# Full 128-row operands for the bias and edge-count matmuls, and a transpose-then-spread path for the attention normaliser

A Trainium2 kernel in raw Bass, reviewed for correctness before it was run.

## The reference

~~~python
import numpy as np
import jax
import jax.numpy as jnp
def _softmax(x, axis=-1):
    return jax.nn.softmax(x, axis=axis)
def _gelu(x):
    return jax.nn.gelu(x, approximate=True)
def _silu(x):
    return jax.nn.silu(x)
def _sigmoid(x):
    return jax.nn.sigmoid(x)
def _layernorm(x, axis=-1, eps=1e-05):
    m = jnp.mean(x, axis=axis, keepdims=True)
    v = jnp.var(x, axis=axis, keepdims=True)
    return (x - m) / jnp.sqrt(v + eps)
def _scatter_add(tgt, idx, src, axis=0):
    return tgt.at[idx].add(src)
def _segment_sum(src, seg, n):
    return jax.ops.segment_sum(src, seg, n)
kernel_name = 'mk_gnn_preln_d2_gnn_r32_8db48f'
def setup_inputs(seed: int=0):
    np.random.seed(seed)
    _w = jnp.asarray
    def _rec_inputs():
        import jax
        import jax.numpy as jnp
        _gk = jax.random.key(seed)
        x = -6.415e-05 + 1 * jax.random.normal(jax.random.fold_in(_gk, 1), (625, 512), jnp.float32)
        src = jax.random.randint(jax.random.fold_in(_gk, 2), (10000,), 0, 625, jnp.int32)
        dst = jax.random.randint(jax.random.fold_in(_gk, 3), (10000,), 0, 625, jnp.int32)
        _o = jnp.argsort(dst, stable=True)
        src = src[_o]
        dst = dst[_o]
        edge_type_3 = jax.random.randint(jax.random.fold_in(_gk, 13), (10000,), 0, 3, jnp.int32)
        node_type_3 = jax.random.randint(jax.random.fold_in(_gk, 14), (625,), 0, 3, jnp.int32)
        return (x, src, dst, edge_type_3, node_type_3)
    x, src, dst, edge_type_3, node_type_3 = _rec_inputs()
    def _L0_gnn_setup():
        import jax, jax.numpy as jnp
        import numpy as np
        N_NODES = 625
        N_EDGES = 150000
        D_IN = 512
        D_OUT = 512
        N_REL = 3
        N_NT = 3
        key = jax.random.key(seed)
        ks = jax.random.split(key, 8)
        x = jax.random.normal(ks[0], (N_NODES, D_IN), dtype=jnp.float32)
        W_rel = jax.random.normal(ks[1], (N_REL, D_IN, D_OUT), dtype=jnp.float32) * 0.02
        b_rel = jnp.zeros((N_REL, D_OUT), dtype=jnp.float32)
        W_self = jax.random.normal(ks[2], (N_NT, D_IN, D_OUT), dtype=jnp.float32) * 0.02
        b_self = jnp.zeros((N_NT, D_OUT), dtype=jnp.float32)
        edge_src = jax.random.randint(ks[3], (N_EDGES,), 0, N_NODES, dtype=jnp.int32)
        edge_dst = jax.random.randint(ks[4], (N_EDGES,), 0, N_NODES, dtype=jnp.int32)
        edge_type = jax.random.randint(ks[5], (N_EDGES,), 0, N_REL, dtype=jnp.int32)
        node_type = jax.random.randint(ks[6], (N_NODES,), 0, N_NT, dtype=jnp.int32)
        return {'x': x, 'W_rel': W_rel, 'b_rel': b_rel, 'W_self': W_self, 'b_self': b_self, 'edge_src': edge_src, 'edge_dst': edge_dst, 'edge_type': edge_type, 'node_type': node_type}
    _L0_gnn_all = _L0_gnn_setup()
    _L0_gnn_in = {k: v for k, v in _L0_gnn_all.items() if k in ('W_rel', 'b_rel', 'W_self', 'b_self')}
    del _L0_gnn_all
    def _L1_gnn_setup():
        import jax, jax.numpy as jnp
        import numpy as np
        from math import sqrt
        N = 50000
        E = 25000
        D_EMB = 512
        DK = 64
        DV = 64
        HEADS = 8
        def _attention_message(Q, K, V, senders, receivers, n_nodes):
            scale = 1.0 / sqrt(Q.shape[-1])
            scores = jnp.einsum('ehd,ehd->eh', Q[receivers], K[senders]) * scale
            smax = jax.ops.segment_max(scores, receivers, num_segments=n_nodes)
            ex = jnp.exp(scores - smax[receivers])
            denom = jax.ops.segment_sum(ex, receivers, num_segments=n_nodes)
            att = ex / denom[receivers]
            out = jax.ops.segment_sum(att[:, :, None] * V[senders], receivers, num_segments=n_nodes)
            return (out, att)
        key = jax.random.key(seed)
        k1, k2, k3, k4 = jax.random.split(key, 4)
        x = jax.random.normal(k1, (N, D_EMB), dtype=jnp.float32)
        edge_index = jax.random.randint(k2, (2, E), 0, N, dtype=jnp.int64)
        out_qkv = (2 * DK + DV) * HEADS
        W_qkv = jax.random.normal(k3, (out_qkv, D_EMB), dtype=jnp.float32) / sqrt(D_EMB)
        b_qkv = jnp.zeros((out_qkv,), dtype=jnp.float32)
        W_ff = jax.random.normal(k4, (D_EMB, DV * HEADS), dtype=jnp.float32) / sqrt(DV * HEADS)
        b_ff = jnp.zeros((D_EMB,), dtype=jnp.float32)
        return {'x': x, 'edge_index': edge_index, 'W_qkv': W_qkv, 'b_qkv': b_qkv, 'W_ff': W_ff, 'b_ff': b_ff}
    _L1_gnn_all = _L1_gnn_setup()
    _L1_gnn_in = {k: v for k, v in _L1_gnn_all.items() if k in ('W_qkv', 'b_qkv', 'W_ff', 'b_ff')}
    del _L1_gnn_all
    return {'x': x, 'src': src, 'dst': dst, 'edge_type_3': edge_type_3, 'node_type_3': node_type_3, 'L0_gnn_W_rel': _L0_gnn_in['W_rel'], 'L0_gnn_b_rel': _L0_gnn_in['b_rel'], 'L0_gnn_W_self': _L0_gnn_in['W_self'], 'L0_gnn_b_self': _L0_gnn_in['b_self'], 'L1_gnn_W_qkv': _L1_gnn_in['W_qkv'], 'L1_gnn_b_qkv': _L1_gnn_in['b_qkv'], 'L1_gnn_W_ff': _L1_gnn_in['W_ff'], 'L1_gnn_b_ff': _L1_gnn_in['b_ff']}
def reference(x, src, dst, edge_type_3, node_type_3, L0_gnn_W_rel, L0_gnn_b_rel, L0_gnn_W_self, L0_gnn_b_self, L1_gnn_W_qkv, L1_gnn_b_qkv, L1_gnn_W_ff, L1_gnn_b_ff):
    import jax
    import jax.numpy as jnp
    def _L0_gnn_ref(x, W_rel, b_rel, W_self, b_self, edge_src, edge_dst, edge_type, node_type):
        import jax, jax.numpy as jnp
        import numpy as np
        N_NODES = 625
        N_EDGES = 150000
        D_IN = 512
        D_OUT = 512
        N_REL = 3
        N_NT = 3
        xr = jnp.einsum('nd,rde->rne', x, W_rel)
        msg = xr[edge_type, edge_src] + b_rel[edge_type]
        agg = jax.ops.segment_sum(msg, edge_dst, num_segments=N_NODES)
        xs = jnp.einsum('nd,tde->tne', x, W_self)
        h_self = xs[node_type, jnp.arange(N_NODES)] + b_self[node_type]
        return jax.nn.relu(h_self + agg)
    def _L1_gnn_ref(x, edge_index, W_qkv, b_qkv, W_ff, b_ff):
        import jax, jax.numpy as jnp
        import numpy as np
        from math import sqrt
        N = 50000
        E = 25000
        D_EMB = 512
        DK = 64
        DV = 64
        HEADS = 8
        def _attention_message(Q, K, V, senders, receivers, n_nodes):
            scale = 1.0 / sqrt(Q.shape[-1])
            scores = jnp.einsum('ehd,ehd->eh', Q[receivers], K[senders]) * scale
            smax = jax.ops.segment_max(scores, receivers, num_segments=n_nodes)
            ex = jnp.exp(scores - smax[receivers])
            denom = jax.ops.segment_sum(ex, receivers, num_segments=n_nodes)
            att = ex / denom[receivers]
            out = jax.ops.segment_sum(att[:, :, None] * V[senders], receivers, num_segments=n_nodes)
            return (out, att)
        n_nodes = x.shape[0]
        qkv = x @ W_qkv.T + b_qkv
        Q, K, V = jnp.split(qkv, [DK * HEADS, 2 * DK * HEADS], axis=-1)
        Q = Q.reshape(n_nodes, HEADS, DK)
        K = K.reshape(n_nodes, HEADS, DK)
        V = V.reshape(n_nodes, HEADS, DV)
        senders, receivers = (edge_index[0], edge_index[1])
        msg, _ = _attention_message(Q, K, V, senders, receivers, n_nodes)
        out = msg.reshape(n_nodes, HEADS * DV) @ W_ff.T + b_ff
        return out
    edge_index = jnp.stack([src, dst])
    h = jnp.maximum(_layernorm(x, axis=-1), 0.0)
    x = x + _L0_gnn_ref(h, L0_gnn_W_rel, L0_gnn_b_rel, L0_gnn_W_self, L0_gnn_b_self, src, dst, edge_type_3, node_type_3)
    h = jnp.maximum(_layernorm(x, axis=-1), 0.0)
    x = x + _L1_gnn_ref(h, edge_index, L1_gnn_W_qkv, L1_gnn_b_qkv, L1_gnn_W_ff, L1_gnn_b_ff)
    return x
_drawn_inputs = setup_inputs
def setup_inputs(seed=0):
    import zlib
    import numpy as np
    out = dict(_drawn_inputs(seed))
    spreads = {'L0_gnn_b_rel': (0.0, 0.1),
     'L0_gnn_b_self': (0.0, 0.1),
     'L1_gnn_b_qkv': (0.0, 0.1),
     'L1_gnn_b_ff': (0.0, 0.1)}
    factors = {}
    for name, (base, spread) in spreads.items():
        noise = np.random.default_rng([zlib.crc32(name.encode()), seed]).standard_normal(out[name].shape)
        drawn = base * np.exp(spread * noise) if base else spread * noise
        out[name] = jnp.asarray(drawn.astype(out[name].dtype))
    for name, factor in factors.items():
        out[name] = (out[name] * factor).astype(out[name].dtype)
    return out
~~~

## The kernel before

This version passed the check below.

Parts that the change does not touch are left out, as marked.

~~~python
from contextlib import ExitStack
import concourse.bass as bass
from concourse import mybir
F32 = mybir.dt.float32
F32R = mybir.dt.float32r
F16 = mybir.dt.float16
F8 = mybir.dt.float8e4
U32 = mybir.dt.uint32
I32 = mybir.dt.int32
ALU = mybir.AluOpType
ACT = mybir.ActivationFunctionType
AX = mybir.AxisListType
P = 128
BIG = 1.0e30
EPS = 1e-5
EXACT16 = 2048
def gnn_kernel(nc, x_d, src_d, dst_d, etype_d, ntype_d, wrel_d, brel_d, wself_d, bself_d,
               wqkv_d, bqkv_d, wff_d, bff_d, out_d):
    N, D = x_d.shape
    E = src_d.shape[0]
    R = wrel_d.shape[0]
    T = wself_d.shape[0]
    DK = 64
    H = D // DK
    KD = D // P
    NT = -(-N // P)
    NP = NT * P
    LAST = N - (NT - 1) * P
    EVEN = LAST // 16 * 16
    EL = 125
    EC = E // EL
    WIN = 32
    NW = NP // WIN
    G, F = 6, 1
    PIPE_FROM, PIPE_OVER = 8, 11
    HALF = NP // 2
    NK = N + N % 2
    KEY_COLS = (HALF, NK - HALF)
    SORTED = NT + T - 1
    SP = SORTED * P
    KEYS = NT * R * WIN
    SCALE = float(DK) ** -0.5
    BG = 32
    BROWS = 2 * BG + R + T
    NS, NPR = 3, 6
    assert (N, D, E, R, T) == (625, 512, 10000, 3, 3) and EC * EL == E
    with ExitStack() as ctx:
        def sb(name, shape, dt):
            return ctx.enter_context(nc.sbuf_tensor(name, shape, dt))
        def sem(name):
            return ctx.enter_context(nc.semaphore(name))
        xs = sb("xs", [P, NT, D], F32)
        ident = sb("ident", [P, P], F32)
        ident_r = sb("ident_r", [P, P], F32R)
        ident16 = sb("ident16", [P, P], F16)
        bhl = sb("bhl", [BROWS, D], F32R)
        bv_rows = sb("bv_rows", [P, D], F32)
        bff_rows = sb("bff_rows", [P, D], F32)
        ybuf = sb("ybuf", [P, 2, D], F32)
        edges_i = sb("edges_i", [EC, 3, EL], I32)
        edge_keys = sb("edge_keys", [P, 2, 96], F32)
        ntype_i = sb("ntype_i", [NT, P], I32)
        ntype_f = sb("ntype_f", [NT, P], F32)
        type_mask = sb("type_mask", [P, NT, T], F32)
        mask6 = sb("mask6", [P, NT, BROWS], F16)
        sel6 = sb("sel6", [P, R, BROWS], F16)
        bqkv_r = sb("bqkv_r", [3 * KD, P], F32)
        bqk = sb("bqk", [P, 2 * KD], F32)
        chunk_mm = sb("chunk_mm", [EC, 2], F32)
        win_iota = sb("win_iota", [NW, 2], F32)
        c_iota = sb("c_iota", [NW, 2, EC], F32)
        cover = ybuf[0:NW, 1, 0:3 * EC].rearrange("w (k c) -> w k c", k=3)
        win_c = sb("win_c", [NW, 4], F32)
        type_base = sb("type_base", [P, T + 1], F32)
        tile_off = sb("tile_off", [1, 2, 8], F32)
# ... lines 76 to 88 left out
        Z_BYTES = 2 * KD * NP * 4
        W_BYTES = 2 * KD * D * 4
        RAW_BYTES = KD * D * 4
        ARENA = 167936 + NP * 4
        ctx.enter_context(nc.sbuf_tensor("arena", [P, ARENA // 4], F32))
# ... lines 94 to 129 left out
        tile_iota = place("tile_iota", o_r4 + 61280, [P, 8], F32)
        full = place("full", o_r4 + 61312, [P, NT], F32)
        above = place("above", o_r4 + 61344, [P, T, NT], F32)
        place_f = place("place_f", o_r4 + 61408, [P, NT, T], F32)
        place_n = place("place_n", o_r4 + 61472, [P, NT], F32)
        zero_rows = place("zero_rows", o_ss, [P, D], F32)
        mlog = place("mlog", o_r4 + 43136, [P, 2, 512], F32)
        self_sum = place("self_sum", o_ss, [P, NT, D], F32)
        in0 = place("in0", o_z0, [P, NT, D], F32)
        cnt6 = place("cnt6", o_ss + NT * D * 4, [BROWS, NP], F32R)
        wqT, wkT, wvT = (place(name, o_r4 + at * W_BYTES, [P, 2, KD, D], F32R)
                         for at, name in ((1, "wqT"), (0, "wkT"), (2, "wvT")))
        wffT = place("wffT", o_r4 + 49152, [P, 2, KD, D], F32R)
        q_st = place("q_st", o_z0, [P, H, NP], F32R)
        k_hi = place("k_hi", o_z0 + 20480, [P, H, NP], F32R)
        k_lo = place("k_lo", o_z0 + 40960, [P, H, NP], F32R)
        v_sb = place("v_sb", o_z0 + 61440, [P, NT, D], F32)
        qk_f = place("qk_f", o_ss, [P, 2, NP], F32)
        s_sb = place("s_sb", o_ss + 5120, [P, NS, NP], F32)
        p_sb = place("p_sb", o_r4, [P, NPR, NP], F32)
        pT = place("pT", o_z1, [P, NT * H, P], F32)
        msg_f = place("msg_f", o_r4 + 23040, [P, KD, P], F32)
        r_sb = place("r_sb", o_r4 + 25088, [P, KD, P], F32)
        msgT = place("msgT", o_r4 + 27136, [P, 2, 2, KD, P], F32R)
        sorted_d = nc.dram_tensor("sorted_rows", [SP, D], F32, kind="Internal").ap()
        self_d = nc.dram_tensor("self_rows", [SP, D], F32, kind="Internal").ap()
        norm_hl = place("norm_hl", o_r4 + 35328, [P, 2, H, DK], F32R)
        banks = ctx.enter_context(nc.psum_tensor("banks", [P, 8, 512], F32))
        s_fill = sem("s_fill")
        s_ident = sem("s_ident")
        s_edges = sem("s_edges")
        s_nodes = sem("s_nodes")
        s_x = sem("s_x")
        s_bias = sem("s_bias")
        s_b0 = sem("s_b0")
        s_bhi = sem("s_bhi")
# ... lines 166 to 212 left out
        s_kcl = sem("s_kcl")
        s_sc = sem("s_sc")
        s_smax = sem("s_smax")
        s_exp = sem("s_exp")
        s_tr = sem("s_tr")
        s_pta = sem("s_pta")
        s_ptd = sem("s_ptd")
        s_pv = sem("s_pv")
        s_norm = sem("s_norm")
        s_rb = sem("s_rb")
        s_rsb = sem("s_rsb")
        s_msg = sem("s_msg")
        s_mhi = sem("s_mhi")
        s_mlo = sem("s_mlo")
        s_ff = sem("s_ff")
        s_xb = sem("s_xb")
        s_fin = sem("s_fin")
        s_out = [sem("s_out0"), sem("s_out1")]
        def z_units(r):
            return [("z", r, dt, half) for dt in range(KD) for half in range(2)]
        schedule = z_units(0) + z_units(1)
        for it in range(NT):
# ... lines 235 to 249 left out
        EARLY = 6
# ... lines 251 to 262 left out
        ATTENTION = ("score", "smax", "exp", "split_q")
# ... lines 264 to 272 left out
        pipe_no = {u: n for n, u in enumerate(pipe)}
        def pipe_bank(u):
            return banks[:, 2 + pipe_no[u] % 3, :]
        act_units = [u for u in ring if u[0] in ("z", "wt", "h2T", "q", "k")]
        act_done = {u: n + 1 for n, u in enumerate(act_units)}
        m_units = [u for u in ring if u[0] == "m"]
        def m_cols(part):
            return (0, 4 * P) if part == 0 else (4 * P, P)
        TURN, PV, RB, FF, FF_STEP = 3.2, 2.8, 10.8, 2.2, 0.3
        placed = []
        for n in range(EARLY, NT * H):
            placed += [(n, "score", n), (n + 0.1, "smax", n), (n + 0.7, "exp", n)]
        turn_at = [TURN + 4 * f / NT for f in range(NT * NT * H // 4)]
        for f, at in enumerate(turn_at):
            placed += [(at, "turn", f), (at + 0.1, "fill", f)]
        pv_at = [turn_at[((2 * n + 2) * NT - 1) // 4] + PV for n in range(NT * KD)]
        placed += [(pv_at[n // 2 * 2 + 1], "pv", n) for n in range(NT * KD)]
        for it in range(NT):
            msg_at = max(pv_at[(it + 1) * KD - 1], it * H + RB) + 0.1
            placed += [((it + 1) * H, "norm", it), (it * H + RB, "rb", it)]
            if it < NT - 1:
                placed += [(msg_at, "msg", it * KD + a) for a in range(KD)]
                placed += [(msg_at + FF + FF_STEP * kt, "ff", it * KD + kt) for kt in range(KD)]
                placed.append((msg_at + FF + FF_STEP * (KD - 1) + 0.1, "out", it))
            else:
                pair_at = [max(pv_at[it * KD + a // 2 * 2 + 1], it * H + RB) + 0.1 for a in range(KD)]
                placed += [(pair_at[a], "msg", it * KD + a) for a in range(KD)]
                placed += [(pair_at[-1] + FF_STEP * kt, "ff", it * KD + kt) for kt in range(KD)]
                placed.append((pair_at[-1] + FF_STEP * KD, "out", it))
        attention = [(kind, n) for _, kind, n in sorted(placed, key=lambda step: step[0])]
        KCOPY = [(a, hh) for a in range(KD) for hh in range(2)]
        def turned_weights(g, part, kt):
            return (wqT, wkT, wvT, wffT)[g][:, part, kt, :]
        def pv_place(it, a):
            return banks[:, 4, a * P:(a + 1) * P] if it < NT - 1 else banks[:, a, 0:P]
        def split_count(n):
            return 4 * min(n, KD) + 2 * max(n - KD, 0)
        WINDOW_CHUNKS, PICK, PICKED, BOUNDS, EDGE_KEYS, MASKS, BIASES = 3, 6, 7, 10, 11, 14, 16
        BIASES_IN = 9 * 16
        FILLS = 25
        RSUMS, SSUMS = NT * (R - 1), R * (NT - 1)
        b_raw = ybuf[0:BROWS, 0, :]
        block = ctx.enter_context(nc.Block())
        @block.sync
        def _(sp):
            sp.dma_start(edges_i[:, 1, :], dst_d.rearrange("(c p) -> c p", p=EL)).then_inc(s_dst, 16)
            sp.dma_start(edges_i[:, 0, :], src_d.rearrange("(c p) -> c p", p=EL)).then_inc(s_edges, 16)
            sp.wait_ge(s_fill, 2)
            sp.dma_start(xs[:, 0:NT - 1, :], x_d[0:(NT - 1) * P, :].rearrange("(t p) d -> p t d", p=P)
                         ).then_inc(s_x, 16)
            sp.dma_start(xs[0:EVEN, NT - 1, :], x_d[(NT - 1) * P:(NT - 1) * P + EVEN, :]).then_inc(s_x, 16)
# ... lines 324 to 330 left out
            for half, (t0, t1) in enumerate(((0, 2), (2, SORTED))):
                sp.dma_start(hs[:, t0:t1, :], sorted_d[t0 * P:t1 * P, :].rearrange("(t p) d -> p t d", p=P)
                             ).then_inc(s_hs[half], 16)
            self_weights(1)
            self_weights(2)
# ... lines 336 to 351 left out
            for it in range(NT):
                rows = P if it < NT - 1 else EVEN
                sp.wait_ge(s_fin, it + 1)
                sp.dma_start(out_d[it * P:it * P + rows, :], ybuf[0:rows, it % 2, :]).then_inc(s_out[it % 2], 16)
            it = NT - 1
            sp.dma_start(out_d[it * P + EVEN:N, :], ybuf[EVEN:LAST, it % 2, :]).then_inc(s_out[it % 2], 16)
            sp.wait_ge(s_out[0], 16 * (-(-NT // 2) + 1))
            sp.wait_ge(s_out[1], 16 * (NT // 2))
        @block.gpsimd
        def _(pool):
            nc.gpsimd.memset(ntype_i[:], 0).then_inc(s_fill, 1)
            nc.gpsimd.memset(xs[:, NT - 1, :], 0.0).then_inc(s_fill, 1)
            nc.gpsimd.memset(ident[:], 0.0).then_inc(s_fill, 1)
            pool.wait_ge(s_fill, 3)
            nc.gpsimd.affine_select(out=ident[:], in_=ident[:], compare_op=ALU.not_equal, fill=1.0, base=0,
                                    pattern=[[-1, P]], channel_multiplier=1).then_inc(s_fill, 1)
            nc.gpsimd.iota(win_iota[:], [[WIN, 2]], base=0, channel_multiplier=WIN,
                           allow_small_or_imprecise_dtypes=True).then_inc(s_fill, 1)
# ... lines 370 to 378 left out
            nc.gpsimd.memset(edge_keys[:], 0.0).then_inc(s_fill, 1)
            pool.wait_ge(s_fill, 4)
            nc.gpsimd.tensor_copy(ident16[:], ident[:]).then_inc(s_fill, 1)
            nc.gpsimd.tensor_copy(ident_r[:], ident[:]).then_inc(s_ident, 1)
            nc.gpsimd.memset(zero_rows[:], 0.0).then_inc(s_fill, 1)
            nc.gpsimd.memset(ones[:], 1.0).then_inc(s_fill, 1)
            nc.gpsimd.memset(type_base[:], 0.0).then_inc(s_fill, 1)
            nc.gpsimd.iota(tile_iota[:], [[1, 8]], base=0, channel_multiplier=0,
                           allow_small_or_imprecise_dtypes=True).then_inc(s_fill, 1)
            nc.gpsimd.iota(full[:], [[P, NT]], base=0, channel_multiplier=0,
                           allow_small_or_imprecise_dtypes=True).then_inc(s_fill, 1)
            pool.wait_ge(s_fill, 17)
            nc.gpsimd.memset(full[:, 0:1], -1.0).then_inc(s_fill, 1)
            nc.gpsimd.affine_select(out=below[:], in_=ones[:], compare_op=ALU.is_gt, fill=0.0, base=0,
                                    pattern=[[1, P]], channel_multiplier=-1).then_inc(s_fill, 1)
            nc.gpsimd.memset(sel6[:], 0.0).then_inc(s_fill, 1)
            nc.gpsimd.memset(mask6[:], 0.0).then_inc(s_fill, 1)
            nc.gpsimd.memset(eps_c[:], EPS).then_inc(s_fill, 1)
            pool.wait_ge(s_fill, 20)
            for r in range(R):
                nc.gpsimd.memset(sel6[:, r, r:BROWS:BG], 1.0).then_inc(s_fill, 1)
            def weights_lo(q, kt):
                pool.wait_ge(s_whi, q + 1)
                nc.gpsimd.tensor_tensor(w_hl[q % 2][:, 1, kt], raw[q % 2][:, kt],
                                        w_hl[q % 2][:, 0, kt].bitcast(F32), ALU.subtract).then_inc(s_wlo, 1)
            pool.wait_ge(s_place, 1)
            pool.wait_ge(s_zero, 16)
            for it in range(NT):
                pool.wait_ge(s_y0, it + 1)
                nc.gpsimd.indirect_dma_start(sorted_d, bass.IndirectOffsetOnAxis(ap=place_u[:, it:it + 1], axis=0),
                                             in0[:, it, :], None).then_inc(s_scat, 16)
            for it in range(NT):
                pool.wait_ge(s_h16hi, it + 1)
                nc.gpsimd.tensor_tensor(h16[:, 1, it, :], in0[:, it, :], h16[:, 0, it, :], ALU.subtract
                                        ).then_inc(s_h16lo, 1)
            for kt in range(KD):
                weights_lo(0, kt)
            pool.wait_ge(s_kept, 16 * SORTED)
            for it in range(NT):
                nc.gpsimd.indirect_dma_start(self_sum[:, it, :], None, self_d,
# ... lines 419 to 422 left out
            for n, u in enumerate(m_units):
                _, it, part = u
                c0, cn = m_cols(part)
                pool.wait_ge(s_ln, n + 1)
                pool.wait_ge(s_ufree, number[u] + 1)
                nc.gpsimd.tensor_tensor(mask_add[:, it, c0:c0 + cn], mask_add[:, it, c0:c0 + cn],
                                        mlog[:, n % 2, 0:cn], ALU.subtract).then_inc(s_mask, 1)
            for kt in range(KD):
                weights_lo(2, kt)
            for it in range(NT):
                pool.wait_ge(s_bias, BIASES_IN)
                pool.wait_ge(s_y, it + 1)
                nc.gpsimd.tensor_tensor(xs[:, it, :], xs[:, it, :], bff_rows[:], ALU.add).then_inc(s_xb, 1)
            pool.wait_ge(s_xb, NT)
            for n, (a, hh) in enumerate(KCOPY):
                pool.wait_ge(s_qk, split_count(a + 1))
                if n:
                    pool.wait_ge(s_kcl, n)
                me, other = 64 * hh, 64 - 64 * hh
                nc.gpsimd.tensor_copy(k_lo[other:other + 64, 2 * a + hh, 0:NK],
                                      k_lo[me:me + 64, 2 * a + hh, 0:NK].bitcast(F32)).then_inc(s_kcl, 1)
            pool.wait_ge(s_kcl, len(KCOPY))
            for n in range(NT * KD):
                it, a = divmod(n, KD)
                pool.wait_ge(s_mhi, n + 1)
                nc.gpsimd.tensor_tensor(msgT[:, it % 2, 1, a], msg_f[:, a], msgT[:, it % 2, 0, a].bitcast(F32),
                                        ALU.subtract).then_inc(s_mlo, 1)
        @block.scalar
        def _(act):
            act.dma_start(edges_i[:, 2, :], etype_d.rearrange("(c p) -> c p", p=EL)).then_inc(s_edges, 16)
            act.wait_ge(s_fill, 1)
            act.dma_start(ntype_i[0:NT - 1, :], ntype_d[0:(NT - 1) * P].rearrange("(t p) -> t p", p=P)
# ... lines 455 to 459 left out
            for g in range(3):
                act.dma_start(b_raw[g * BG:g * BG + R, :], brel_d).then_inc(s_bias, 16)
                act.dma_start(b_raw[g * BG + R:g * BG + R + T, :], bself_d).then_inc(s_bias, 16)
            def weights_hi(q):
                act.wait_ge(s_raw[q % 2], 16 * (q // 2 + 1))
                if q < 2:
                    act.wait_ge(s_pipe, len(pipe))
                else:
                    act.wait_ge(s_gemm, q - 1)
# ... lines 469 to 481 left out
            act.dma_start(sorted_d.rearrange("(t p) d -> p t d", p=P),
                          zero_rows[:].unsqueeze(1).broadcast_to([P, SORTED, D])).then_inc(s_zero, 16)
            store_window(0)
            standard_deviation(0, 0, NT, 1)
# ... lines 486 to 496 left out
            def unit_part(u):
# ... lines 498 to 513 left out
                elif kind == "wt":
                    _, g, kt = u
                    if u == ("wt", 0, 0):
                        act.wait_ge(s_mask, len(m_units))
                    ins = nc.scalar.activation(turned_weights(g, 0, kt), bank(u), ACT.Copy)
                else:
# ... lines 520 to 549 left out
            for w in range(NW):
# ... lines 551 to 554 left out
                if w == 4:
                    act.wait_ge(s_bias, BIASES_IN)
                    nc.scalar.activation(bhl[:], b_raw, ACT.Copy).then_inc(s_bhi, 1)
                if 9 <= w < 9 + NT:
                    h16_hi(w - 9)
# ... lines 560 to 604 left out
            for step in attention:
# ... lines 606 to 615 left out
                elif kind == "rb":
                    act.wait_ge(s_rb, n + 1)
                    if n >= 1:
                        act.wait_ge(s_msg, KD * n)
# ... lines 620 to 628 left out
        def _(dve):
            links = [0]
            def chain(ins):
                links[0] += 1
                ins.then_inc(s_chain, 1)
                dve.wait_ge(s_chain, links[0])
            nc.vector.memset(b_raw, 0.0).then_inc(s_b0, 1)
            dve.wait_ge(s_dst, 16)
            nc.vector.tensor_reduce(chunk_mm[:, 0:1], edges_i[:, 1, :], AX.X, ALU.min).then_inc(s_keys, 1)
# ... lines 638 to 664 left out
            nc.vector.scalar_tensor_tensor(out=edges_f[:, 0, :], in0=tiles_i[:, 0, :], scalar=-float(P),
                                           in1=edges_i[:, 0, :], op0=ALU.mult, op1=ALU.add).then_inc(s_keys, 1)
            nc.vector.tensor_scalar(edges_f[:, 1, :], edges_f[:, 1, :], 1.0, None, ALU.add).then_inc(s_keys, 1)
            dve.wait_ge(s_prep, 2)
            nc.vector.tensor_tensor(pick[:], pick_iota[:],
# ... lines 670 to 749 left out
            def all_groups():
                with dve.If(widest > G):
                    dve.wait_ge(s_adj, NW)
                    for w in range(NW):
# ... lines 754 to 766 left out
                        nc.vector.tensor_tensor(
                            adjT_res[:, :, :, w * WIN:(w + 1) * WIN], counts, adjT[:, :, :, w * WIN:(w + 1) * WIN],
                            ALU.subtract, saturate=False).then_inc(s_stored, 1)
                nc.vector.engine_nop().then_inc(s_whole, 1)
            def unit_part(u):
# ... lines 772 to 776 left out
                if kind == "h2T":
                    it = u[1]
                    nc.vector.scalar_tensor_tensor(
                        out=h2T[:, 1, :, it * P:(it + 1) * P], in0=b.rearrange("p (k i) -> p k i", k=KD), scalar=0.0,
                        in1=h2T[:, 0, :, it * P:(it + 1) * P].bitcast(F32), op0=ALU.max, op1=ALU.subtract
                    ).then_inc(s_ufree, 1)
                elif kind == "cnt":
                    half = u[1]
                    cols = slice(half * HALF, (half + 1) * HALF)
                    lo_rows = slice(2 * BG, BROWS)
                    chain(nc.vector.tensor_copy(cnt6[:, cols], b[0:BROWS, 0:HALF]))
                    nc.vector.tensor_tensor(cnt6[lo_rows, cols], b[lo_rows, 0:HALF],
                                            cnt6[lo_rows, cols].bitcast(F32), ALU.subtract).then_inc(s_ufree, 1)
                elif kind == "z":
                    _, r, dt, half = u
                    cols = slice(half * HALF, (half + 1) * HALF)
                    nc.vector.tensor_tensor(zT[r % 2][:, 1, dt, cols], b[:, 0:HALF],
                                            zT[r % 2][:, 0, dt, cols].bitcast(F32), ALU.subtract
                                            ).then_inc(s_ufree, 1)
                elif kind == "wt":
                    _, g, kt = u
                    nc.vector.tensor_tensor(turned_weights(g, 1, kt), b, turned_weights(g, 0, kt).bitcast(F32),
                                            ALU.subtract).then_inc(s_ufree, 1)
                elif kind == "m":
                    _, it, part = u
# ... lines 802 to 807 left out
                    nc.vector.tensor_scalar(mask_add[:, it, c0:c0 + cn], b[:, 0:cn], 0.0, BIG,
                                            ALU.is_equal, ALU.mult).then_inc(s_ufree, 1)
                elif kind == "v":
                    jt = u[1]
                    dve.wait_ge(s_bias, BIASES_IN)
                    nc.vector.tensor_tensor(v_sb[:, jt, :], b, bv_rows[:], ALU.add).then_inc(s_ufree, 1)
                elif kind == "q":
                    nc.vector.engine_nop().then_inc(s_ufree, 1)
                else:
                    nc.vector.engine_nop().then_inc(s_ufree, 1)
                    if u[2] == 1:
                        split_k(u[1])
# ... lines 820 to 872 left out
            for w in range(NW):
# ... lines 874 to 882 left out
                if w == 10:
                    dve.wait_ge(s_bhi, 1)
                    nc.vector.tensor_tensor(bhl[BG:BG + R + T, :], b_raw[BG:BG + R + T, :],
                                            bhl[BG:BG + R + T, :].bitcast(F32), ALU.subtract).then_inc(s_blo, 1)
            all_groups()
            def relation_sum(n):
# ... lines 889 to 891 left out
                nc.vector.tensor_tensor(rel_sum[:, jt, :], adjT[:, jt, 0, :] if step == 0 else rel_sum[:, jt, :],
                                        adjT[:, jt, step + 1, :], ALU.add).then_inc(s_rsum, 1)
            def source_sum(n):
                r, step = divmod(n, NT - 1)
                if step:
                    dve.wait_ge(s_ssum, n)
                nc.vector.tensor_tensor(src_sum[:, r, :], adjT[:, 0, r, :] if step == 0 else src_sum[:, r, :],
                                        adjT[:, step + 1, r, :], ALU.add).then_inc(s_ssum, 1)
            def sums_beside(u):
                n = z_units(0).index(u) if u[1] == 0 else KD * 2 + z_units(1).index(u)
# ... lines 902 to 934 left out
            for step in attention:
# ... lines 936 to 943 left out
                                          banks[:, 5 + n % 2, :].rearrange("p (s i) -> p s i", s=4)
                                          ).then_inc(s_ptd, 1)
                elif kind == "norm":
                    dve.wait_ge(s_exp, H * (n + 1))
                    if n >= 1:
                        dve.wait_ge(s_rb, n)
                    chain(nc.vector.reciprocal(recip[:, n % 2, :], denom[:, n, :]))
                    chain(nc.vector.scalar_tensor_tensor(out=norm[:], in0=neg_max[:, n, :], scalar=BIG / 2,
                                                         in1=recip[:, n % 2, :], op0=ALU.is_lt, op1=ALU.mult))
                    spread = norm[:].unsqueeze(2).broadcast_to([P, H, DK])
                    chain(nc.vector.tensor_copy(norm_hl[:, 0], spread))
                    nc.vector.tensor_tensor(norm_hl[:, 1], spread, norm_hl[:, 0].bitcast(F32),
                                            ALU.subtract).then_inc(s_norm, 1)
                elif kind == "msg":
                    it, a = divmod(n, KD)
                    if it == NT - 1:
                        dve.wait_ge(s_pv, n + 1)
                    elif a == 0:
                        dve.wait_ge(s_pv, KD * (it + 1))
                    if a == 0:
                        dve.wait_ge(s_rsb, it + 1)
                    if it >= 1:
                        dve.wait_ge(s_mlo, n + 1 - KD)
                    nc.vector.tensor_tensor(msg_f[:, a], pv_place(it, a), r_sb[:, a],
                                            ALU.mult).then_inc(s_msg, 1)
                elif kind == "out":
                    dve.wait_ge(s_ff, n + 1)
# ... lines 971 to 976 left out
        def _(pe):
            mm = nc.tensor.matmul
            PASSES = ((0, 0), (0, 1), (1, 0))
# ... lines 980 to 986 left out
            mm(banks[0:EC, 3, 64:64 + NW], win_c[:, 2:3].broadcast_to([NW, EC]), ident[0:NW, 0:NW], start=True,
               stop=True, skip_group_check=True).then_inc(s_prep, 1)
            pe.wait_ge(s_keys, PICK)
            for k in range(2):
# ... lines 991 to 1006 left out
            def first_chunks(w):
                if w >= 2:
                    pe.wait_ge(s_adj, w - 1)
                for k in range(G):
                    pe.wait_ge(s_hot, w * G + k + 1)
                    mm(banks[:, w % 2, 0:KEYS], row_hot[:, w % 2, k, :], key_hot[:, w % 2, k, :],
                       start=(k == 0), stop=True, skip_group_check=True).then_inc(s_slot, 1)
            first_chunks(0)
            pe.wait_ge(s_type, 1 + T)
# ... lines 1016 to 1023 left out
            def all_chunks():
                with pe.If(widest > G):
                    pe.wait_ge(s_adj, NW)
                    for w in range(NW):
# ... lines 1028 to 1032 left out
                        with pe.Fori(0, count, F):
                            pe.wait_ge(s_further, pe.snap(filled, min_val=1, max_val=1 << 20))
                            pe.reg_add(filled, filled, F)
                            for k in range(F):
                                mm(banks[:, w % 2, 0:KEYS], further_row[:, k, :], further_key[:, k, :],
                                   start=False, stop=True, skip_group_check=True).then_inc(s_taken, 1)
                        mm(banks[:, w % 2, 500:501], ident16[:], ident16[:, 0:1], start=False, stop=True,
                           skip_group_check=True).then_inc(s_again, 1)
            def pipe_unit(u):
                kind, t = u
# ... lines 1043 to 1057 left out
            def take_bank(u):
# ... lines 1059 to 1062 left out
                if number[u] >= 3:
# ... lines 1064 to 1066 left out
                    else:
                        pe.wait_ge(s_ufree, number[u] - 2)
            def unit(u):
                kind = u[0]
                take_bank(u)
                b = bank(u)
                if kind == "h2T":
                    it = u[1]
                    pe.wait_ge(s_y, it + 1)
                    rows = ybuf[:, it % 2, :]
                    for kt in range(KD):
                        ins = nc.tensor.transpose(b[:, kt * P:(kt + 1) * P], rows[:, kt * P:(kt + 1) * P], ident[:])
                elif kind == "cnt":
                    half = u[1]
                    cols = slice(half * HALF, (half + 1) * HALF)
                    if half == 0:
                        pe.wait_ge(s_ssum, SSUMS)
                        pe.wait_ge(s_keys, MASKS)
                        pe.wait_ge(s_fill, FILLS)
                    for it in range(NT):
                        a, z = max(it * P, half * HALF), min((it + 1) * P, (half + 1) * HALF)
                        if a < z:
                            mm(b[0:BROWS, a - half * HALF:z - half * HALF], mask6[:, it, :],
                               ident16[:, a - it * P:z - it * P], start=(a == half * HALF), stop=False,
                               skip_group_check=True)
                    with pe.If(widest > EXACT16 // EL):
                        for r in range(R):
                            for jt in range(NT):
                                for part in (adjT_res, adjT):
                                    ins = mm(b[0:BROWS, 0:HALF], sel6[:, r, :], part[:, jt, r, cols], start=False,
                                             stop=(part is adjT and r == R - 1 and jt == NT - 1),
                                             skip_group_check=True)
                        ins.then_inc(s_unit, 1)
                    with pe.Else():
                        for r in range(R):
                            ins = mm(b[0:BROWS, 0:HALF], sel6[:, r, :], src_sum[:, r, cols], start=False,
                                     stop=(r == R - 1), skip_group_check=True)
                        ins.then_inc(s_unit, 1)
                    return
                elif kind == "z":
                    _, r, dt, half = u
                    cols = slice(half * HALF, (half + 1) * HALF)
                    if (r, dt, half) == (0, 0, 0):
                        pe.wait_ge(s_h16lo, NT)
                    feats = slice(dt * P, (dt + 1) * P)
                    pairs = [(p, jt) for jt in range(NT) for p in range(2)]
                    def add(adj, pick, start, stop):
                        for n, (p, jt) in enumerate(pick):
                            ins = mm(b[:, 0:HALF], h16[:, p, jt, feats], adj[:, jt, r, cols],
                                     start=(start and n == 0), stop=(stop and n == len(pick) - 1),
# ... lines 1117 to 1150 left out
                elif kind in ("q", "k"):
# ... lines 1152 to 1154 left out
                    if a == 0 and kind == "k":
                        pe.wait_ge(s_ufree, number[("h2T", 2 if half == 0 else NT - 1, 0)] + 1)
                    n = 0
                    for kt in range(KD):
# ... lines 1159 to 1163 left out
                else:
                    pe.wait_ge(s_ufree, number[("h2T", u[1], 0)] + 1)
                    ins = gemm(b, h2T, u[1], wvT, 0, D)
                ins.then_inc(s_unit, 1)
# ... lines 1168 to 1207 left out
            for u in schedule:
# ... lines 1209 to 1217 left out
                if it == 0:
                    pe.wait_ge(s_wlo, KD * (r + 1))
                    pe.wait_ge(s_ufree, number[("z", r, KD - 1, 1)] + 1)
                if r == 1:
                    if it == 0:
                        pe.wait_ge(s_blo, 1)
                        pe.wait_ge(s_ufree, number[("cnt", 1, 0)] + 1)
                    mm(banks[:, it, :], cnt6[:, it * P:(it + 1) * P], bhl[:], start=False, stop=False,
                       skip_group_check=True)
# ... lines 1227 to 1231 left out
            for step in attention:
# ... lines 1233 to 1235 left out
                elif kind == "turn":
                    pe.wait_ge(s_exp, (4 * n + 3) // NT + 1)
                    if n < 2:
                        pe.wait_ge(s_uhi, len(act_units))
                        pe.wait_ge(s_ufree, max(number[u] for u in ring if number[u] % 3 == n) + 1)
                    if n >= 2:
                        pe.wait_ge(s_pta if n % 2 == 0 else s_ptd, n // 2)
# ... lines 1243 to 1247 left out
                elif kind == "pv":
# ... lines 1249 to 1251 left out
                    pe.wait_ge(s_ptd, (f + 1) // 2)
                    if a == 0 and it == NT - 1:
                        pe.wait_ge(s_smax, NT * H)
                    elif a == 0 and it >= 1:
                        pe.wait_ge(s_msg, KD * it)
                    for jt in range(NT):
                        for hh in range(2):
                            s = ((2 * n + hh) * NT + jt) % (NT * H)
                            h = 2 * a + hh
                            ins = mm(pv_place(it, a)[64 * hh:64 * hh + 64],
                                     v_sb[:, jt, h * DK:(h + 1) * DK], pT[:, s, :],
                                     start=(jt == 0), stop=(jt == NT - 1), skip_group_check=True)
                    ins.then_inc(s_pv, 1)
                elif kind == "rb":
                    pe.wait_ge(s_norm, n + 1)
                    if n >= 1:
                        pe.wait_ge(s_fin, n)
                    if n == 0:
                        pe.wait_ge(s_ident, 1)
                    for a in range(KD):
                        for p in range(2):
                            ins = mm(banks[:, 7, a * P:(a + 1) * P],
                                     norm_hl[:, p, 2 * a:2 * a + 2, :].rearrange("p h d -> p (h d)"),
                                     ident_r[:], start=(a == 0 and p == 0), stop=(p == 1), skip_group_check=True)
                    ins.then_inc(s_rb, 1)
                elif kind == "ff":
                    it, kt = divmod(n, KD)
                    pe.wait_ge(s_mlo, n + 1)
                    if kt == 0:
                        pe.wait_ge(s_rsb, it + 1)
                    for k, (pl, pw) in enumerate(PASSES):
                        ins = mm(banks[:, 7, :], msgT[:, it % 2, pl, kt, :], wffT[:, pw, kt, :],
                                 start=(kt == 0 and k == 0), stop=(kt == KD - 1 and k == len(PASSES) - 1),
                                 skip_group_check=True)
                    if kt == KD - 1:
                        ins.then_inc(s_ff, 1)
# ... lines 1288 to 1292 left out
INPUTS = ["x", "src", "dst", "edge_type_3", "node_type_3", "L0_gnn_W_rel", "L0_gnn_b_rel", "L0_gnn_W_self",
          "L0_gnn_b_self", "L1_gnn_W_qkv", "L1_gnn_b_qkv", "L1_gnn_W_ff", "L1_gnn_b_ff"]
def kernel(**inputs):
# ... lines 1296 to 1300 left out
    for name in INPUTS:
        a = np.ascontiguousarray(inputs[name])
        arrays[f"in_{name}_dram"] = a
        args.append(nc.dram_tensor(f"in_{name}_dram", a.shape, mybir.dt.from_np(a.dtype), kind="ExternalInput").ap())
    shape = inputs["x"].shape
    args.append(nc.dram_tensor("out_0_dram", shape, F32, kind="ExternalOutput").ap())
# ... lines 1307 to 1310 left out
~~~

## The change

The edge-count and bias matmuls are widened from 70 rows to a full 128, with zero padding, so that every weight load has 128 columns. The softmax normaliser was broadcast over 64 columns per head and sent through eight matmuls per tile. It is now packed as 16 high/low columns, turned once by `nturn`, multiplied by a pair mask on VectorE in `nrows`, and spread over heads by a single matmul in `rb`. GpSimd builds the constant masks `side` and `pair` once, after the projection units have finished.

~~~diff
--- before.py
+++ after.py
@@ -52,19 +52,19 @@
         xs = sb("xs", [P, NT, D], F32)
         ident = sb("ident", [P, P], F32)
         ident_r = sb("ident_r", [P, P], F32R)
         ident16 = sb("ident16", [P, P], F16)
-        bhl = sb("bhl", [BROWS, D], F32R)
+        bhl = sb("bhl", [P, D], F32R)
         bv_rows = sb("bv_rows", [P, D], F32)
         bff_rows = sb("bff_rows", [P, D], F32)
         ybuf = sb("ybuf", [P, 2, D], F32)
         edges_i = sb("edges_i", [EC, 3, EL], I32)
         edge_keys = sb("edge_keys", [P, 2, 96], F32)
         ntype_i = sb("ntype_i", [NT, P], I32)
         ntype_f = sb("ntype_f", [NT, P], F32)
         type_mask = sb("type_mask", [P, NT, T], F32)
-        mask6 = sb("mask6", [P, NT, BROWS], F16)
-        sel6 = sb("sel6", [P, R, BROWS], F16)
+        mask6 = sb("mask6", [P, NT, P], F16)
+        sel6 = sb("sel6", [P, R, P], F16)
         bqkv_r = sb("bqkv_r", [3 * KD, P], F32)
         bqk = sb("bqk", [P, 2 * KD], F32)
         chunk_mm = sb("chunk_mm", [EC, 2], F32)
         win_iota = sb("win_iota", [NW, 2], F32)
@@ -135,9 +135,9 @@
         zero_rows = place("zero_rows", o_ss, [P, D], F32)
         mlog = place("mlog", o_r4 + 43136, [P, 2, 512], F32)
         self_sum = place("self_sum", o_ss, [P, NT, D], F32)
         in0 = place("in0", o_z0, [P, NT, D], F32)
-        cnt6 = place("cnt6", o_ss + NT * D * 4, [BROWS, NP], F32R)
+        cnt6 = place("cnt6", o_ss + NT * D * 4, [P, NP], F32R)
         wqT, wkT, wvT = (place(name, o_r4 + at * W_BYTES, [P, 2, KD, D], F32R)
                          for at, name in ((1, "wqT"), (0, "wkT"), (2, "wvT")))
         wffT = place("wffT", o_r4 + 49152, [P, 2, KD, D], F32R)
         q_st = place("q_st", o_z0, [P, H, NP], F32R)
@@ -152,9 +152,14 @@
         r_sb = place("r_sb", o_r4 + 25088, [P, KD, P], F32)
         msgT = place("msgT", o_r4 + 27136, [P, 2, 2, KD, P], F32R)
         sorted_d = nc.dram_tensor("sorted_rows", [SP, D], F32, kind="Internal").ap()
         self_d = nc.dram_tensor("self_rows", [SP, D], F32, kind="Internal").ap()
-        norm_hl = place("norm_hl", o_r4 + 35328, [P, 2, H, DK], F32R)
+        norm_hl = place("norm_hl", o_r4 + 35328, [P, P], F32R)
+        norm_rows = place("norm_rows", o_r4 + 35840, [P, KD, P], F32R)
+        side_f = place("side_f", o_r4 + 37888, [P, 2, DK], F32)
+        side = place("side", o_r4 + 38400, [P, 2, DK], F32R)
+        pair_f = place("pair_f", o_r4 + 38912, [P, 2, KD], F32)
+        pair = place("pair", o_r4 + 38944, [P, KD], F32)
         banks = ctx.enter_context(nc.psum_tensor("banks", [P, 8, 512], F32))
         s_fill = sem("s_fill")
         s_ident = sem("s_ident")
         s_edges = sem("s_edges")
@@ -218,8 +223,11 @@
         s_pta = sem("s_pta")
         s_ptd = sem("s_ptd")
         s_pv = sem("s_pv")
         s_norm = sem("s_norm")
+        s_side = sem("s_side")
+        s_turned = sem("s_turned")
+        s_rows = sem("s_rows")
         s_rb = sem("s_rb")
         s_rsb = sem("s_rsb")
         s_msg = sem("s_msg")
         s_mhi = sem("s_mhi")
@@ -278,8 +286,9 @@
         m_units = [u for u in ring if u[0] == "m"]
         def m_cols(part):
             return (0, 4 * P) if part == 0 else (4 * P, P)
         TURN, PV, RB, FF, FF_STEP = 3.2, 2.8, 10.8, 2.2, 0.3
+        NORM_TURN = 9.0
         placed = []
         for n in range(EARLY, NT * H):
             placed += [(n, "score", n), (n + 0.1, "smax", n), (n + 0.7, "exp", n)]
         turn_at = [TURN + 4 * f / NT for f in range(NT * NT * H // 4)]
@@ -288,9 +297,10 @@
         pv_at = [turn_at[((2 * n + 2) * NT - 1) // 4] + PV for n in range(NT * KD)]
         placed += [(pv_at[n // 2 * 2 + 1], "pv", n) for n in range(NT * KD)]
         for it in range(NT):
             msg_at = max(pv_at[(it + 1) * KD - 1], it * H + RB) + 0.1
-            placed += [((it + 1) * H, "norm", it), (it * H + RB, "rb", it)]
+            placed += [((it + 1) * H, "norm", it), (it * H + NORM_TURN, "nturn", it),
+                       (it * H + NORM_TURN + 0.1, "nrows", it), (it * H + RB, "rb", it)]
             if it < NT - 1:
                 placed += [(msg_at, "msg", it * KD + a) for a in range(KD)]
                 placed += [(msg_at + FF + FF_STEP * kt, "ff", it * KD + kt) for kt in range(KD)]
                 placed.append((msg_at + FF + FF_STEP * (KD - 1) + 0.1, "out", it))
@@ -310,9 +320,9 @@
         WINDOW_CHUNKS, PICK, PICKED, BOUNDS, EDGE_KEYS, MASKS, BIASES = 3, 6, 7, 10, 11, 14, 16
         BIASES_IN = 9 * 16
         FILLS = 25
         RSUMS, SSUMS = NT * (R - 1), R * (NT - 1)
-        b_raw = ybuf[0:BROWS, 0, :]
+        b_raw = ybuf[:, 0, :]
         block = ctx.enter_context(nc.Block())
         @block.sync
         def _(sp):
             sp.dma_start(edges_i[:, 1, :], dst_d.rearrange("(c p) -> c p", p=EL)).then_inc(s_dst, 16)
@@ -396,8 +406,30 @@
             nc.gpsimd.memset(eps_c[:], EPS).then_inc(s_fill, 1)
             pool.wait_ge(s_fill, 20)
             for r in range(R):
                 nc.gpsimd.memset(sel6[:, r, r:BROWS:BG], 1.0).then_inc(s_fill, 1)
+            def norm_masks():
+                links = [0]
+                def step(ins):
+                    links[0] += 1
+                    ins.then_inc(s_side, 1)
+                    pool.wait_ge(s_side, links[0])
+                pool.wait_ge(s_ufree, len(ring))
+                nc.gpsimd.memset(side_f[:], 1.0).then_inc(s_side, 1)
+                nc.gpsimd.memset(pair_f[:], 1.0).then_inc(s_side, 1)
+                nc.gpsimd.memset(norm_hl[:, 2 * H:P].bitcast(F32), 0.0).then_inc(s_side, 1)
+                links[0] = 3
+                pool.wait_ge(s_side, 3)
+                step(nc.gpsimd.affine_select(out=side_f[:], in_=side_f[:], compare_op=ALU.is_ge, fill=0.0, base=0,
+                                             pattern=[[-H, 2], [0, DK]], channel_multiplier=1))
+                step(nc.gpsimd.affine_select(out=side_f[:], in_=side_f[:], compare_op=ALU.is_ge, fill=0.0,
+                                             base=H - 1, pattern=[[H, 2], [0, DK]], channel_multiplier=-1))
+                step(nc.gpsimd.affine_select(out=pair_f[:], in_=pair_f[:], compare_op=ALU.is_ge, fill=0.0, base=0,
+                                             pattern=[[-H, 2], [-2, KD]], channel_multiplier=1))
+                step(nc.gpsimd.affine_select(out=pair_f[:], in_=pair_f[:], compare_op=ALU.is_ge, fill=0.0, base=1,
+                                             pattern=[[H, 2], [2, KD]], channel_multiplier=-1))
+                nc.gpsimd.tensor_copy(side[:], side_f[:]).then_inc(s_side, 1)
+                nc.gpsimd.tensor_tensor(pair[:], pair_f[:, 0, :], pair_f[:, 1, :], ALU.add).then_inc(s_side, 1)
             def weights_lo(q, kt):
                 pool.wait_ge(s_whi, q + 1)
                 nc.gpsimd.tensor_tensor(w_hl[q % 2][:, 1, kt], raw[q % 2][:, kt],
                                         w_hl[q % 2][:, 0, kt].bitcast(F32), ALU.subtract).then_inc(s_wlo, 1)
@@ -441,8 +473,9 @@
                 me, other = 64 * hh, 64 - 64 * hh
                 nc.gpsimd.tensor_copy(k_lo[other:other + 64, 2 * a + hh, 0:NK],
                                       k_lo[me:me + 64, 2 * a + hh, 0:NK].bitcast(F32)).then_inc(s_kcl, 1)
             pool.wait_ge(s_kcl, len(KCOPY))
+            norm_masks()
             for n in range(NT * KD):
                 it, a = divmod(n, KD)
                 pool.wait_ge(s_mhi, n + 1)
                 nc.gpsimd.tensor_tensor(msgT[:, it % 2, 1, a], msg_f[:, a], msgT[:, it % 2, 0, a].bitcast(F32),
@@ -783,9 +816,9 @@
                 elif kind == "cnt":
                     half = u[1]
                     cols = slice(half * HALF, (half + 1) * HALF)
                     lo_rows = slice(2 * BG, BROWS)
-                    chain(nc.vector.tensor_copy(cnt6[:, cols], b[0:BROWS, 0:HALF]))
+                    chain(nc.vector.tensor_copy(cnt6[:, cols], b[:, 0:HALF]))
                     nc.vector.tensor_tensor(cnt6[lo_rows, cols], b[lo_rows, 0:HALF],
                                             cnt6[lo_rows, cols].bitcast(F32), ALU.subtract).then_inc(s_ufree, 1)
                 elif kind == "z":
                     _, r, dt, half = u
@@ -949,12 +982,22 @@
                         dve.wait_ge(s_rb, n)
                     chain(nc.vector.reciprocal(recip[:, n % 2, :], denom[:, n, :]))
                     chain(nc.vector.scalar_tensor_tensor(out=norm[:], in0=neg_max[:, n, :], scalar=BIG / 2,
                                                          in1=recip[:, n % 2, :], op0=ALU.is_lt, op1=ALU.mult))
-                    spread = norm[:].unsqueeze(2).broadcast_to([P, H, DK])
-                    chain(nc.vector.tensor_copy(norm_hl[:, 0], spread))
-                    nc.vector.tensor_tensor(norm_hl[:, 1], spread, norm_hl[:, 0].bitcast(F32),
+                    if n == 0:
+                        dve.wait_ge(s_ufree, len(ring))
+                    by_side = norm[:].rearrange("p (a b) -> p b a", b=2)
+                    parts = norm_hl[:, 0:2 * H].rearrange("p (b a q) -> p b a q", b=2, a=KD)
+                    chain(nc.vector.tensor_copy(parts[:, :, :, 0], by_side))
+                    nc.vector.tensor_tensor(parts[:, :, :, 1], by_side, parts[:, :, :, 0].bitcast(F32),
                                             ALU.subtract).then_inc(s_norm, 1)
+                elif kind == "nrows":
+                    dve.wait_ge(s_turned, n + 1)
+                    if n == 0:
+                        dve.wait_ge(s_side, 9)
+                    nc.vector.tensor_tensor(
+                        norm_rows[:], banks[:, 7, 0:P].unsqueeze(1).broadcast_to([P, KD, P]),
+                        pair[:].unsqueeze(2).broadcast_to([P, KD, P]), ALU.mult).then_inc(s_rows, 1)
                 elif kind == "msg":
                     it, a = divmod(n, KD)
                     if it == NT - 1:
                         dve.wait_ge(s_pv, n + 1)
@@ -1085,22 +1128,22 @@
                         pe.wait_ge(s_fill, FILLS)
                     for it in range(NT):
                         a, z = max(it * P, half * HALF), min((it + 1) * P, (half + 1) * HALF)
                         if a < z:
-                            mm(b[0:BROWS, a - half * HALF:z - half * HALF], mask6[:, it, :],
+                            mm(b[:, a - half * HALF:z - half * HALF], mask6[:, it, :],
                                ident16[:, a - it * P:z - it * P], start=(a == half * HALF), stop=False,
                                skip_group_check=True)
                     with pe.If(widest > EXACT16 // EL):
                         for r in range(R):
                             for jt in range(NT):
                                 for part in (adjT_res, adjT):
-                                    ins = mm(b[0:BROWS, 0:HALF], sel6[:, r, :], part[:, jt, r, cols], start=False,
+                                    ins = mm(b[:, 0:HALF], sel6[:, r, :], part[:, jt, r, cols], start=False,
                                              stop=(part is adjT and r == R - 1 and jt == NT - 1),
                                              skip_group_check=True)
                         ins.then_inc(s_unit, 1)
                     with pe.Else():
                         for r in range(R):
-                            ins = mm(b[0:BROWS, 0:HALF], sel6[:, r, :], src_sum[:, r, cols], start=False,
+                            ins = mm(b[:, 0:HALF], sel6[:, r, :], src_sum[:, r, cols], start=False,
                                      stop=(r == R - 1), skip_group_check=True)
                         ins.then_inc(s_unit, 1)
                     return
                 elif kind == "z":
@@ -1261,20 +1304,23 @@
                             ins = mm(pv_place(it, a)[64 * hh:64 * hh + 64],
                                      v_sb[:, jt, h * DK:(h + 1) * DK], pT[:, s, :],
                                      start=(jt == 0), stop=(jt == NT - 1), skip_group_check=True)
                     ins.then_inc(s_pv, 1)
-                elif kind == "rb":
+                elif kind == "nturn":
                     pe.wait_ge(s_norm, n + 1)
                     if n >= 1:
                         pe.wait_ge(s_fin, n)
                     if n == 0:
                         pe.wait_ge(s_ident, 1)
-                    for a in range(KD):
-                        for p in range(2):
-                            ins = mm(banks[:, 7, a * P:(a + 1) * P],
-                                     norm_hl[:, p, 2 * a:2 * a + 2, :].rearrange("p h d -> p (h d)"),
-                                     ident_r[:], start=(a == 0 and p == 0), stop=(p == 1), skip_group_check=True)
-                    ins.then_inc(s_rb, 1)
+                        pe.wait_ge(s_side, 9)
+                    mm(banks[:, 7, 0:P], norm_hl[:], ident_r[:],
+                       start=True, stop=True).then_inc(s_turned, 1)
+                elif kind == "rb":
+                    pe.wait_ge(s_rows, n + 1)
+                    if n == 0:
+                        pe.wait_ge(s_side, 9)
+                    mm(banks[:, 7, :], side[:].rearrange("p b d -> p (b d)"),
+                       norm_rows[:].rearrange("p a i -> p (a i)"), start=True, stop=True).then_inc(s_rb, 1)
                 elif kind == "ff":
                     it, kt = divmod(n, KD)
                     pe.wait_ge(s_mlo, n + 1)
                     if kt == 0:
~~~

## The check

The check is the build for the chip, then a run in the instruction-level simulator with its race detector on. The run must end, and the outputs must be finite and agree with the reference within bounds. The ways it can end:

A. it passes
B. a data race: two accesses to the same memory (SBUF, PSUM or DRAM) that nothing orders, a PSUM bank conflict among them
C. a semaphore race: a wait that different increments can meet, or an increment or clear that is not ordered with a wait and can change what the wait sees
D. deadlock or hang: instructions wait on each other for ever, whether the build finds the cycle, the simulator stops, or the run times out
E. NaN or inf turns up in an output or on the way
F. wrong values: finite, but they differ from the reference by more than the check allows
G. a read of memory that was never written or still holds another tile's data, or an access out of bounds
H. the build refuses the kernel: no space, an operand or instruction that the hardware rules do not allow, or a check of the builder such as low-precision accumulation
I. the chip stops the program with an error

## The review, before the run

**Masks.** The first select on `side_f` keeps p − 8b ≥ 0 and the second keeps 7 − p + 8b ≥ 0, so `side[c,b,:]` is 1 exactly for c in 8b..8b+7. `pair_f` keeps 8b+2k ≤ p ≤ 8b+2k+1, and adding the two b planes gives `pair[c,a]=1` for a = (c mod 8)//2. Both are zero for c ≥ 16.

**Layout.** `parts` puts head 2a+b, part q at column 8b+2a+q. `rb` therefore yields hi+lo of norm[i, 2a+b] at row (b,d), column (a,i), the layout that `r_sb` held before. The values are already float32r, and multiplying them by 0 or 1 and rounding again changes nothing. The output is 512 fp32, one bank.

**Arena reuse.** `norm_hl` through `pair` occupy o_r4+35328 to 38960, inside the old `norm_hl` range (to 39424) and inside `wvT` (32768 to 49152). The early GpSimd writer waits `pool.wait_ge(s_ufree, len(ring))`. VectorE gives one `s_ufree` per ring unit after reading that unit's result, so the v matmuls have finished reading `wvT`. `msgT` ends at exactly 35328.

**`s_side`.** Three memsets, four chained selects, one copy and one add make 9. PE and VectorE both wait for 9. GpSimd's memset covers columns 16–127 and VectorE writes columns 0–15, so the two are disjoint and every column is written.

**Bank 7.**
- `nturn` waits `s_norm` and, from the second tile, `s_fin >= n`, so the previous ff result has been read.
- `nrows` waits `s_turned`, and `rb` waits `s_rows` before overwriting the bank.
- ScalarE's copy is followed by ff, which waits `s_rsb`.
- The last ring user of the bank is ordered through `s_exp` and `s_norm`.

**WAR on `norm_hl` and `norm_rows`.** `norm` n waits `s_rb >= n`, and `nrows` n follows it in VectorE order. Both reads of the previous tile are therefore complete.

**Deadlock from moving the `s_fin` wait earlier.**
- `pv_at` for the last pair of a tile is 8it+13.2, so `msg_at` is 8it+13.3, the last ff is 8it+16.4 and `out` is 8it+16.5.
- For the previous tile this puts ff at 8it+8.4 and `out` at 8it+8.5, before `nturn` at 9.0 and `nrows` at 9.1.
- The `score`/`nturn` and `smax`/`nrows` ties sort stably with `score` and `smax` first.
- The pv at 9.2 needs msg from 5.3.
- In the last tile, `out` of tile 3 is at 40.5 and `nturn` at 41.0.
- GpSimd reaches `norm_masks` on work that finishes before attention, so there is no cycle.

**Widened bias path.**
- `b_raw` is zeroed on all partitions, and `mask6` and `sel6` are zeroed whole. The ones use `r:BROWS:BG`, so rows 70–127 of `cnt6` and `bhl` are zero.
- The `sel6` matmuls write all 128 rows and all 320 columns before VectorE reads `b[:, 0:HALF]`.
- `cnt6` keeps its column range, so instruction-level ordering against `s_sb` holds on the added partitions.
- `cover` uses the other half of `ybuf`.

**Operand rules.** `nrows` has one PSUM input and one SBUF input. The new matmuls pair float32r with float32r, with start and stop both set. The missing `skip_group_check` is consistent with closed one-matmul groups.

**Least trust.** Two build questions stand out.
- Space: `mask6` grows by 580 bytes and `sel6` by 348, 928 per partition. The visible tensors plus the 170496-byte arena come to about 198950. The Trainium skill's SBUF page gives about 208 KiB usable, 212992 bytes. The omitted allocations, probably including a 12.8 KB `mask_add`, would leave less than 1 KB.
- The memset through `norm_hl[:, 2 * H:P].bitcast(F32)`: this is the only visible producer of a float32r matmul operand that does not write float32r. A builder that insists on rounded producers could object. The data is exact zero, so values are not at risk.

Neither is shown to fail.

A 0.77, B 0.04, C 0.01, D 0.03, E 0.01, F 0.02, G 0.02, H 0.09, I 0.01

Forecast: A

## The result

The version passed the check. It also gave the right result on a Trainium2 chip.

## Which parts matter

Each of these was run through the same check:

- the change without its part at lines 400 to 787 (from `def weights_lo(q, kt):`) of the kernel before: was refused by the build ("AssertionError: tensor_copy partition size mismatch: AP[0] has 128 partitions, AP[1] has 70 partitions /   line 1330, in kernel: gnn_kernel(nc, *args) /   line 638, in gnn_kernel: @block.vector")
- the change without its part at lines 953 to 1096 (from `spread = norm[:].unsqueeze(2).broadcast_to([P, H, DK])`) of the kernel before: was refused by the build ("AssertionError: tensor_copy free size mismatch: AP[0] has 1 elements per partition, AP[1] has 512 elements per partition /   line 1343, in kernel: gnn_kernel(nc, *args) /   line 661, in gnn_kernel: @block.vector")
- the change without its part at lines 1102 to 1276 (from `ins = mm(b[0:BROWS, 0:HALF], sel6[:, r, :], src_sum[:, r, cols], start`) of the kernel before: was refused by the build ("AssertionError: matmul output partition dimension mismatch: expected 128 (lhsT free dimension), but got 70 /   line 1350, in kernel: gnn_kernel(nc, *args) /   line 1019, in gnn_kernel: @block.tensor")

## Why

The run passed and the chip agreed. The three runs with a part left out were all refused by the build over shapes: 128 against 70 partitions in a `tensor_copy`, 1 against 512 elements per partition, and an expected 128 against 70 in a matmul output. They show that the parts must move together. They test no ordering and no numerics, so what follows rests on the code and the passing run.

**Masks over old weights.** `norm_hl` to `pair` lie at o_r4+35328 to 38960, inside `wvT` (32768 to 49152). `norm_masks` first executes `pool.wait_ge(s_ufree, len(ring))`. For a v unit VectorE increments `s_ufree` on the add that reads its bank, so the matmuls that read `wvT` are over. VectorE's own write of `norm_hl` has the matching `dve.wait_ge(s_ufree, len(ring))` at `n == 0`. Without the GpSimd wait, the memset of `side_f` could land on weights still being read (not run).

**Count of 9.** Three memsets, four `step` selects, one copy and one add increment `s_side`. PE's `nturn` and VectorE's `nrows` wait for 9. The work uses its own semaphore, so `FILLS = 25` is undisturbed. A wait for 10 would never be met (not run).

**Bank 7.** Within a tile the chain is `nturn` → `s_turned` → `nrows` → `s_rows` → `rb` → `s_rb` → the copy to `r_sb` → `s_rsb` → `ff`. Between tiles, `pe.wait_ge(s_fin, n)` holds `nturn` until the earlier output step. `norm` waits `s_rb >= n`, which also protects `norm_hl` and `norm_rows`.

**Position of `nturn`.** For a middle tile, the previous tile's last `ff` sorts at 8it+8.4 and its `out` at 8it+8.5, both before `nturn` at 8it+9.0. If `NORM_TURN` were 8.2, `nturn` would stand ahead of that last `ff` in PE's order. It would wait for `s_fin` from an `out` that waits for `s_ff`, and the `ff` giving `s_ff` would stand behind it: a deadlock (not run). `rb` at 10.8 had far more margin than the new 0.6.

**Values.** Column 8b+2a+q holds part q of head 2a+b. `pair` keeps row c only in block (c mod 8)//2, and `side` sums rows 8b to 8b+7. The result at row (b,d), block a, is high plus low of head 2a+b, which `msg` multiplies against `pv_place(it, a)`.

**Zero padding.** The bias matmul now contracts over 128 rows, so both tails must be finite and their products zero. `nc.vector.memset(b_raw, 0.0)` now covers all partitions. `sel6` and `mask6` are zeroed whole, so the widened copy of `b` puts zeros in the tail of `cnt6`. Had the memset stayed at 70 rows under a 128-row copy, the copy into `bhl` would read never-written rows of `ybuf` (not run).

**Not settled.** The widened matmuls in `pe.If(widest > EXACT16 // EL)` need `widest` above 16. About 512 edges per 32-node window, in chunks of 125, suggest that these inputs take the `Else`. The computation of `widest` is left out, so which branch ran is not shown. The margin of SBUF left is not printed either; the build only shows that it fits.

## On a chip

A simulator pass alone would leave open whether PSUM behaves the same on silicon. Here the stated result answers that for the run made: the chip gave the right result. Other data, and any branch that these inputs do not take, remain open; that rests on the code.

## The review in hindsight

The forecast was right. The deciding step was placing the moved `s_fin` wait among real schedule times: "the last ff is 8it+16.4", hence 8it+8.4 for the previous tile, before `nturn` at 9.0. That ruled out the deadlock that the earlier wait could have caused. The count of 9 ruled out a hang on `s_side`, and the trace of columns through `parts`, `pair` and `side` ruled out a wrong layout.

Two doubts were left open honestly, the space estimate and the memset through a bitcast view of a float32r tensor. The build accepted both.

One sentence is too broad: VectorE gives `s_ufree` "after reading that unit's result". For q and k units the code issues `nc.vector.engine_nop().then_inc(s_ufree, 1)`, which reads nothing. The conclusion stands because the v units are the ones that read `wvT`, and theirs is a real read.

The review also did not separate the `If` and `Else` arms of the widened count matmuls, though the inputs probably exercise only one.

## What to carry to other kernels

When a reduced operand is widened to the full partition count, follow every producer and consumer together: the build refused each version here that left one side at the old shape. Shape checks say nothing of the padding's contents, so find the line that zeroes the new rows on both sides of the contraction. When a wait moves earlier in a scheduled stream, compute the position of the instruction that satisfies it, and of those that this instruction waits for in turn, and see that none of them stands behind the wait on its own engine.
